# A change to a kernel

A Trainium2 kernel in raw Bass. Each change is traced through the code before it is run; then its result is given, and at the end why.

## The inputs

From the reference program:

~~~python
kernel_name = 'mk_xattn_ffn_d1_seqx_r4_475a6a'
~~~

The reference program's inputs, by name, type and shape:

~~~text
x: float32 [2, 512, 512]
ctx_2048: float32 [2, 1024, 512]
L0_xattn_q_w: float32 [512, 512]
L0_xattn_q_b: float32 [512]
L0_xattn_k_w: float32 [512, 512]
L0_xattn_k_b: float32 [512]
L0_xattn_v_w: float32 [512, 512]
L0_xattn_v_b: float32 [512]
L0_xattn_k_img_w: float32 [512, 512]
L0_xattn_k_img_b: float32 [512]
L0_xattn_v_img_w: float32 [512, 512]
L0_xattn_v_img_b: float32 [512]
L0_xattn_o_w: float32 [512, 512]
L0_xattn_o_b: float32 [512]
L0_xattn_norm_q_w: float32 [512]
L0_xattn_norm_k_w: float32 [512]
L0_xattn_norm_k_img_w: float32 [512]
L0_ffn_in_gamma: float32 [512]
L0_ffn_in_beta: float32 [512]
L0_ffn_agg_w: float32 [512, 512]
L0_ffn_agg_b: float32 [512]
L0_ffn_pn_gamma: float32 [512]
L0_ffn_pn_beta: float32 [512]
L0_ffn_d1_w: float32 [512, 2048]
L0_ffn_d1_b: float32 [2048]
L0_ffn_d2_w: float32 [2048, 512]
L0_ffn_d2_b: float32 [512]
L0_ffn_bc_w: float32 [512, 512]
L0_ffn_bc_b: float32 [512]
L0_ffn_gate_w: float32 [512, 512]
L0_ffn_gate_b: float32 [512]
L0_ffn_out_gamma: float32 [512]
L0_ffn_out_beta: float32 [512]
~~~

## The kernel

This version passes the check below. Parts that the changes do not touch are left out, as marked.

~~~python
from contextlib import ExitStack
import numpy as np
import concourse.bass as bass
from concourse import mybir
F32 = mybir.dt.float32
F32R = mybir.dt.float32r
ALU = mybir.AluOpType
ACT = mybir.ActivationFunctionType
AX = mybir.AxisListType
P = 128
D = 512
KC = D // P
NB = 2
TOK = 512
KEYS = 1024
IMG = 257
IMG_CHUNK = IMG // P
NH = 16
HD = D // NH
HPG = P // HD
NG = NH // HPG
QH = TOK // 2
NU = 2 * NB * NG
CH = KEYS // P
PAIRS = 6
NP = 4
ORDER = (3, 4, 5, 6, 7, 2, 0, 1)
N_ADDED = 5
HALF_1_DONE = 1 + max(ORDER.index(c) for c in range(4, 8))
NX = 4
XS = 6
# ... lines 32 to 39 stand in the diff
K_STEPS = 4
O_AT = ((38, 40), (67, 66), (101, 102))
EPS_LN = 1e-5
EPS = 1e-6
SCALE = 1.0 / float(np.sqrt(np.float32(HD)))
COLS = ['L0_xattn_q_b', 'L0_xattn_k_b', 'L0_xattn_k_img_b', 'L0_xattn_norm_q_w', 'L0_xattn_norm_k_w',
        'L0_xattn_norm_k_img_w', 'L0_xattn_v_b', 'L0_xattn_v_img_b', 'L0_ffn_in_gamma', 'L0_ffn_in_beta',
        'L0_ffn_pn_gamma', 'L0_ffn_pn_beta']
# ... lines 48 to 56 stand in the diff
def make_plan():
    plan = []
    add = lambda *e: plan.append(e)
    def proj(tile, ocs=range(KC)):
        kind = TILES[tile]
        for oc in ocs:
            for piece in range(2 if kind[0] == 'k' and kind[2] == 0 else 1):
                add('proj', tile, oc, piece)
    def v(b, chunks):
        for c in chunks:
            if c == IMG_CHUNK:
                add('vimg', b)
                add('vstore', b, c)
            add('v', b, c)
            add('vstore', b, c if c < IMG_CHUNK else c + 1)
    split = lambda name: add('split', SPLIT_OF[name])
    for kc in range(KC):
        add('split', 2 * kc)
        add('split', 2 * kc + 1)
        add('k01', kc)
    add('consts')
    split('c00')
    split('wki')
    proj(0)
    proj(1, (0,))
    split('wvi')
    proj(1, (1,))
    split('wv')
    add('sumsq', 0)
    proj(1, (2, 3))
    add('xstat', 1)
    add('xnorm', 1)
    for c in range(4):
        v(0, (c,))
        add('norm', 0, c)
        if c == 1:
            split('wq')
        if c == 1:
            add('sumsq', 1)
    v(0, (4,))
    add('xstat', 0)
    add('norm', 1, 0)
    v(0, (5,))
# ... lines 100 to 146 left out
    before = {0: (('norm', 4, 1), ('load_v', 0), ('load_v', 1)), 1: (('sumsq', 5), ('norm', 4, 2)), 2: (('norm', 4, 3), ('norm', 5, 0)),
              3: (('norm', 5, 1), ('norm', 5, 2)), 4: (('norm', 5, 3), ('load_k', 2, 1), ('load', 2))}
    for c in range(CH):
# ... lines 150 to 153 left out
        if c == 3:
            add('maxes', 0)
        if c == 5:
            add('shift', 0)
        if c == 6:
            add('spread', 0)
    ahead = 8 + LEAD
    extra, post = {}, {}
    def at(step, *e):
        extra.setdefault(step, []).append(e)
        if e[0] == 'ch_stat':
            post.setdefault(step, []).append(('ch_rstd', e[1]))
    def behind(step, *e):
        post.setdefault(step, []).append(e)
    def summed(step, *e):
        behind(step, *e)
        behind(step, 'ch_stat', e[1] + 3 if e[0] == 'ch_sum' else 2)
        at(step + 1, 'ch_rstd', e[1] + 3 if e[0] == 'ch_sum' else 2)
    at(67, 'ch_row')
    at(69, 'ch_stat', 0)
    at(70, 'ch_ln', 0)
    at(70, 'ch_stat', 1)
    at(71, 'ch_ln', 1)
    at(72, 'ch_turn', 0)
    for k in range(K_STEPS):
        s = 8 * (9 + k)
        if k == 0:
            summed(s + 1, 'ch_agg', 0)
        behind(s + 2, 'ch_ln', 2 + k)
        at(s + 3, 'ch_copy', 2 + k)
        at(s + 4, 'ch_turn', 1 + k)
        for kc in range(KC):
            at(s + 5, 'ch_d1', k, kc)
        at(s + 6, 'ch_gelu', k)
        at(s + 7, 'ch_hT', k)
        for m in range(KC):
            at(s + 8, 'ch_d2', k, m)
        if k < K_STEPS - 1:
            summed(s + 9, 'ch_sum', k)
        else:
            behind(s + 9, 'ch_sum', k)
            behind(s + 9, 'ch_copy', 3 + k)
    s = 8 * (9 + K_STEPS) + 2
# ... lines 197 to 216 stand in the diff
                behind(O_AT[k][n], 'o', k, n)
            else:
                extra.setdefault(O_AT[k][n], []).insert(0, ('o', k, n))
    assert max(extra) < 8 * NU
    values = 0
    def loads(r):
        if r % 8 == 5 and r // 8 + 3 < NU:
            add('load_k', r // 8 + 3, 1)
        if r % 8 == 0 and r > 0 and r // 8 + 2 < NU:
            add('load', r // 8 + 2)
        if r % 8 == 1 and r // 8 + 1 < NU and r > 8:
            add('load_v', r // 8 + 1)
    def value_products(end):
        nonlocal values
        while values < end:
            add('PV', values)
            values += 1
            if values % 8 == 0:
                u = values // 8 - 1
                if u not in FOLDED or values // 8 in PAIRED:
                    add('sums', u)
                add('attn', u)
                if u not in FOLDED and values // 8 not in PAIRED:
                    add('attn_log', u)
                    add('attn_exp', u)
    def fillers(r):
        if r == 2:
            add('late', r)
        elif r == 10:
            add('phase2')
        elif r % 8 == 7 and 2 <= r // 8 < XS + 2:
            add('bias', r // 8 - 2)
        elif r in LATE_AT:
            add('late', 3 + LATE_AT.index(r))
        for e in extra.get(r, []):
            plan.append(e)
    def maxima(t):
        if t % 8 == 0 and t // 8 <= NU:
            add('maxes', t // 8 - 1)
        if t < 8 * NU:
            add('S1', t)
    r = 0
    while r < 8 * NU + 2:
        t = r + ahead
        if r // 8 in PAIRED:
            add('S2', r)
            if r % 8 == 2 and r > 8:
                add('attn_log', r // 8 - 1)
            loads(r)
            maxima(t)
            maxima(t + 1)
            add('S2', r + 1)
            if r % 8 == 2 and r > 8:
                add('attn_exp', r // 8 - 1)
            loads(r + 1)
            if t % 8 == 0 and t <= 8 * NU:
                add('shift', t // 8 - 1)
                add('spread', t // 8 - 1)
            value_products(r)
            fillers(r)
            fillers(r + 1)
            if r % 8 == 4 and r > 8:
                add('weigh', r // 8 - 1)
            plan += post.get(r, []) + post.get(r + 1, [])
            r += 2
            continue
        if r < 8 * NU:
            add('S2', r)
            if t % 8 == 1 and t <= 8 * NU + 1:
                add('shift', t // 8 - 1)
            loads(r)
        value_products(min(r, 8 * NU))
        if r % 8 == 1 and r // 8 - 1 in FOLDED:
            add('sums', r // 8 - 1)
            add('attn_log', r // 8 - 1)
        if r % 8 == 2 and r // 8 - 1 in FOLDED:
            add('attn_exp', r // 8 - 1)
        if t % 8 == 0 and t // 8 <= NU:
            add('maxes', t // 8 - 1)
        fillers(r)
        if r % 8 == (3 if r // 8 - 1 in FOLDED else 1) and 8 < r < 8 * NU:
            add('weigh', r // 8 - 1)
        if t < 8 * NU:
            add('S1', t)
        if t % 8 == 1 and t <= 8 * NU + 1:
# ... lines 302 to 308 stand in the diff
TILE_TOKENS = (0, 1, 1, 0, 1, 0)
PIECES = [(n, kc) for kc in range(KC) for n in ('c01', 'wk')]
SPLITS = [n for n, kc in PIECES] + ['c00', 'wki', 'wvi', 'wv', 'wq', 'c10', 'c11a', 'c11b']
# ... lines 312 to 318 stand in the diff
def build(nc, T, out):
    plan = make_plan()
    jobs = [e for e in plan if e[0] in JOBS and not (e[0] in ('ch_d1', 'ch_d2') and e[2] < KC - 1)
            and not (e[0] == 'f_gate' and e[2] == 0)]
    for n, e in enumerate(plan):
        if e[0] in ('ch_d1', 'ch_d2', 'f_gate') and e[2] == 0:
            end = plan.index((e[0], e[1], 1 if e[0] == 'f_gate' else KC - 1))
            within = [x for x in plan[n:end] if x[0] in JOBS and x[:2] != e[:2]]
            assert not within, within
    job_at = {e: n for n, e in enumerate(jobs)}
    in_plan = {e: n for n, e in enumerate(plan)}
    last_v = job_at[('v', 1, CH - 1)]
    n_s1 = sum(in_plan[e] < in_plan[('S1', 0)] for e in jobs)
    bank_of = [n % 8 if n < n_s1 else SHARED_BANK if n > last_v or e[0] == 'shift' else 3 + (n - n_s1) % 4 for n, e in enumerate(jobs)]
    for n, e in enumerate(jobs):
        if e[0] == 'ch_d1' or e[0] == 'ch_turn' and 1 <= e[1] <= K_STEPS:
            bank_of[n] = SUM_BANK
    tile_bank = {n: n % 3 for n in range(2 * (8 + LEAD))}
    tile_after = {n: ('tile', n - 3) for n in range(3, 2 * (8 + LEAD))}
    job_after = {}
    free = [SHARED_BANK, 0, 1, 2]
    user = {SHARED_BANK: ('job', job_at[('shift', 0)])}
    user.update({n % 3: ('tile', n) for n in range(2 * (8 + LEAD) - 3, 2 * (8 + LEAD))})
    step = 0
    def take(banks, who):
        bank = next(b for b in free if b in banks)
        free.remove(bank)
        free.append(bank)
        was, user[bank] = user[bank], who
        return bank, was
    for e in plan:
        if e[0] == 'S2':
            step = e[1]
        paired = step // 8 in PAIRED
        if e[0] == 'S1' and e[1] >= 8 + LEAD:
            for n in (2 * e[1], 2 * e[1] + 1):
                tile_bank[n], tile_after[n] = take((0, 1, 2, SHARED_BANK) if paired else (0, 1, 2), ('tile', n))
        elif e in job_at and job_at[e] > last_v and bank_of[job_at[e]] != SUM_BANK and e != ('shift', 0):
            n = job_at[e]
            late = in_plan[e] > in_plan[('S1', 8 * NU - 1)] and (n - 1 in job_after or e[0].startswith('f_'))
            bank_of[n], job_after[n] = take((0, 1, 2, SHARED_BANK) if paired or late else (SHARED_BANK,), ('job', n))
    def adds_before(u):
        return sum(N_ADDED - 1 + (v in FOLDED) for v in range(u))
    def emptied(n):
        eng = JOBS[jobs[n][0]]
        return eng, sum(JOBS[e[0]] == eng for e in jobs[:n + 1])
# ... lines 365 to 382 left out
    with ctx:
        base = (nc.sbuf_base + 63) // 64 * 64
        KB_ = 1024
# ... lines 386 to 440 left out
        pair0 = sb("pair0", [P, 2 * QH], F32, arena + 43 * KB_)
        pair1 = sb("pair1", [P, 2 * QH], F32, rest + 20 * KB_ + 512)
        d2 = sb("d2", [P, HID // P, D], F32, arena + 65 * KB_)
        wbuf = sb("wbuf", [P, KC, D], F32, rest)
        o = rest + 8 * KB_
        chx = sb("chx", [32, D], F32, o)
        th = sb("th", [32, D], F32, o + 2 * KB_)
        hb = sb("hb", [P, D], F32, o + 4 * KB_)
        hT = sb("hT", [P, KC, P], F32, o + 6 * KB_)
        tT = sb("tT", [P, KC, 32], F32, o + 8 * KB_)
        x2e = sb("x2e", [P, 8 - XS, D], F32, arena)
        x2n = sb("x2n", [P, NX, D], F32, arena + 4 * KB_)
        wg = sb("wg", [P, KC, D], F32, arena + 65 * KB_)
        gbias = sb("gbias", [P, D], F32R, arena + 12 * KB_)
        onesr = sb("onesr", [P, P], F32R, arena + 14 * KB_)
        xTt = sb("xTt", [P, 2, 2, KC, P], F32R, arena + 24 * KB_)
        g_parts = sb("g_parts", [P, 2, KC, D], F32R, arena + 73 * KB_)
        zt = sb("zt", [P, NX, D], F32, arena + 16 * KB_)
        attT = sb("attT", [P, NG, QH], F32, rest + 16 * KB_ + 512)
        bcb1 = sb("bcb1", [P, D], F32, rest + 20 * KB_ + 512)
        x2s = sb("x2s", [P, XS, D], F32, rest + 22 * KB_ + 512)
        def residual(f):
            return x2s[:, f, :] if f < XS else x2e[:, f - XS, :]
        psum = ctx.enter_context(nc.psum_tensor("psum", [P, 8, 512], F32))
        score2 = psum[:, 4:6, :].rearrange("p b n -> p (b n)")
        kscr = nc.dram_tensor("kscr", (2, NB, D, KEYS), F32).ap()
        iscr = nc.dram_tensor("iscr", (4 * HPG, HPG, KEYS), F32).ap()
        qscr = nc.dram_tensor("qscr", (2, 2, D, NB * QH), F32).ap()
        vscr = nc.dram_tensor("vscr", (NB, CH + 1, P, D), F32).ap()
        def sem(name):
            return ctx.enter_context(nc.semaphore(name))
        const_loaded = sem("const_loaded")
        rows_loaded = sem("rows_loaded")
        ind_copied = sem("ind_copied")
        ind_placed = [sem(f"ind_placed{i}") for i in range(3)]
        x_loaded = [sem(f"x_loaded{i}") for i in range(2)]
        piece_loaded = [sem(f"piece_loaded{i}") for i in range(len(PIECES))]
        in_loaded = {n: sem("loaded_" + n) for n in SPLITS[len(PIECES):]}
        hi_done = sem("hi_done")
        lo_done = sem("lo_done")
        x_mean = sem("x_mean")
        x_rstd = sem("x_rstd")
        xn_done = sem("xn_done")
# ... lines 484 to 491 stand in the diff
        hl_stored = [sem(f"hl_stored{i}") for i in range(2)]
        v_stored = [sem(f"v_stored{i}") for i in range(4)]
        q_loaded = [sem(f"q_loaded{i}") for i in range(3)]
        k_loaded = [[sem(f"k{half}_loaded{i}") for i in range(3)] for half in range(2)]
        v_loaded = [sem(f"v_loaded{i}") for i in range(2)]
        s1_done = sem("s1_done")
        max_done = sem("max_done")
        negm_done = sem("negm_done")
        negm_order = sem("negm_order")
        s2_done = sem("s2_done")
        exp2_done = sem("exp2_done")
        pv_done = sem("pv_done")
        pv_emptied = sem("pv_emptied")
        sum_logged = sem("sum_logged")
        rsum_done = sem("rsum_done")
        added_done = sem("added_done")
        attn_mult = sem("attn_mult")
        attn_done = sem("attn_done")
        act_order = sem("act_order")
        dve_order = sem("dve_order")
        pool_order = sem("pool_order")
        qw_ready = sem("qw_ready")
        ones_ready = sem("ones_ready")
        res_loaded, res2_loaded = sem("res_loaded"), sem("res2_loaded")
        res_ready = sem("res_ready")
        late_loaded = {n: sem("loaded_" + n) for n in ('wg', 'd1', 'd2')}
        wo_loaded, w_loaded = sem("wo_loaded"), sem("w_loaded")
        chx_zero = sem("chx_zero")
        row_loaded = sem("row_loaded")
        ch_stats = sem("ch_stats")
        ch_rstd = sem("ch_rstd")
        ch_summed = sem("ch_summed")
        ch_norm = sem("ch_norm")
        gelu_in = sem("gelu_in")
        gelu_done = sem("gelu_done")
        tb_ready = sem("tb_ready")
        f_stats = sem("f_stats")
        f_rstd = sem("f_rstd")
        x2_stats = sem("x2_stats")
# ... lines 531 to 537 stand in the diff
        mix_done = sem("mix_done")
        x2b_ready = sem("x2b_ready")
        out_ready = sem("out_ready")
        out_stored = sem("out_stored")
        pieces_before = [sum(len(pieces(t)) for t in range(n)) * KC for n in range(7)]
        def stores_of(tiles):
            return 16 * (4 * tiles // 2)
        def v_stores(slot, chunks):
            return 16 * ((chunks - slot + 3) // 4)
        n_const, n_rows = 2, 1 + 3 + 4 + 2
        tok_of = {('k', 0, 0): 'c00', ('k', 0, 1): 'c01', ('k', 1, 0): 'c10', ('k', 1, 1): 'c11b'}
        def last_job(test):
            return max(n for n, e in enumerate(jobs) if test(e))
        last_q = [last_job(lambda e: e[0] == 'proj' and e[1] == 3 - h) for h in range(2)]
        def split_parts(i):
            name = SPLITS[i]
            if i < len(PIECES):
                kc = PIECES[i][1]
                if name == 'wk':
                    return w_in['wk'][:, kc, :], w_parts['wk'][:, 0, kc, :], w_parts['wk'][:, 1, kc, :], piece_loaded[i]
                return c_in['c01'][:, kc, :], token_parts[0][:, 0, kc, :], token_parts[0][:, 1, kc, :], piece_loaded[i]
            if name[0] == 'w':
                return w_in[name][:], w_parts[name][:, 0], w_parts[name][:, 1], in_loaded[name]
            if name[:3] == 'c11':
                kc = slice(0, 2) if name[3] == 'a' else slice(2, 4)
                return c_in['c11'][:, kc, :], token_parts[0][:, 0, kc, :], token_parts[0][:, 1, kc, :], in_loaded[name]
            return c_in[name][:], token_parts[1][:, 0], token_parts[1][:, 1], in_loaded[name]
        last_k = last_job(lambda e: e[0] == 'proj')
        def ctx_of(name):
            c0 = int(name[1]) * KEYS + int(name[2]) * 512
            return T['ctxT'].rearrange("(k p) n -> p k n", p=P)[:, :, c0:c0 + 512]
        def x2n_of(f):
            return (x2n_done, f + 1) if f < XS else (x2n_last, f - XS + 1)
        block = ctx.enter_context(nc.Block())
        @block.sync
        def _(sp):
            x_t = T['x'].rearrange("b (q p) d -> p b q d", p=P)
            def load_w(name):
                sp.dma_start(w_in[name][:], T[name].rearrange("(k p) n -> p k n", p=P)).then_inc(in_loaded[name], 16)
            def load_c(name):
                sp.dma_start(c_in[name][:], ctx_of(name)).then_inc(in_loaded[name], 16)
            def load_x(h):
                for b in range(NB):
                    sp.dma_start(xin[:, 4 * h + 2 * b:4 * h + 2 * b + 2, :], x_t[:, b, 2 * h:2 * h + 2, :]).then_inc(x_loaded[h], 16)
# ... lines 582 to 592 left out
            for i, n in enumerate(('d2_b', 'agg_b', 'bc_b')):
# ... lines 594 to 607 left out
            def vstore(b, c):
                i = (CH + 1) * b + c
                n = job_at[('vimg', b)] if c == IMG_CHUNK else job_at[('v', b, c - (c > IMG_CHUNK))]
                sp.wait_ge(emptied_by['act'], emptied(n)[1])
# ... lines 612 to 681 left out
            def ch_row():
                sp.wait_ge(emptied_by['dve'], emptied(job_at[('o', 1, 1)])[1])
# ... lines 684 to 686 left out
            def f_out(f):
# ... lines 688 to 691 left out
            steps = {'norm': norm, 'vstore': vstore, 'load_k': load_k, 'load_q': load_q, 'load': load, 'load_v': load_v, 'phase2': phase2,
                     'ch_row': ch_row, 'f_out': f_out}
            for e in plan:
                if e[0] in steps:
                    steps[e[0]](*e[1:])
            sp.wait_ge(out_stored, 16 * 8)
        @block.tensor
        def _(pe):
            def open_bank(n):
# ... lines 701 to 703 left out
                elif m is not None:
                    eng, count = emptied(m)
                    pe.wait_ge(emptied_by[eng], count)
# ... lines 707 to 730 left out
            def proj(tile, oc, piece):
# ... lines 732 to 737 left out
                if oc == 0 and piece == 0:
                    if kind[0] == 'q':
                        pe.wait_ge(emptied_by['dve'], emptied(job_at[('xT', kind[1], 3)])[1])
# ... lines 741 to 765 left out
            def bank_before_attention(bank):
                eng, count = emptied(before_in_bank(bank, last_v + 1))
                pe.wait_ge(emptied_by[eng], count)
            def S1(t):
# ... lines 770 to 776 left out
                for qt in range(2):
# ... lines 778 to 782 left out
                    else:
                        eng, count = emptied(tile_after[n][1])
                        pe.wait_ge(emptied_by[eng], count)
                    pe.matmul(psum[:, tile_bank[n], :], qst[0:96, slot, jj, qt * P:(qt + 1) * P],
                              kst[0:96, slot, jj, half * 512:(half + 1) * 512], start=True, stop=True).then_inc(s1_done, 1)
            def S2(r):
# ... lines 789 to 794 left out
                if c == 0:
                    pe.wait_ge(shift_written, u + 1)
# ... lines 797 to 847 left out
            def shift(u):
                ps = open_bank(job_at[('shift', u)])
# ... lines 850 to 863 left out
            def ch_turn(i):
                ps = open_bank(job_at[('ch_turn', i)])
                src = chx
                if i == 1 + K_STEPS:
                    pe.wait_ge(emptied_by['act'], emptied(job_at[('ch_sum', K_STEPS - 1)])[1])
# ... lines 869 to 884 left out
            def ch_d1(k, kc):
                ps = psum[:, SUM_BANK, :]
                if kc == 0:
                    open_bank(job_at[('ch_d1', k, KC - 1)])
                    pe.wait_ge(attn_done, 9 + k)
                    pe.wait_ge(emptied_by['dve'], emptied(job_at[('ch_turn', 1 + k)])[1])
                    if k == 0:
                        pe.wait_ge(late_loaded['d1'], 64)
                for j in range(4):
                    mm = pe.matmul(ps[32 * j:32 * j + 32, :], tT[:, kc, :], d1[:, kc, 512 * j:512 * (j + 1)],
                                   start=(kc == 0), stop=(kc == KC - 1))
                if kc == KC - 1:
                    mm.then_inc(job_done, 1)
            def ch_hT(k):
                ps = open_bank(job_at[('ch_hT', k)])
                pe.wait_ge(gelu_done, k + 1)
                for m in range(4):
                    mm = pe.transpose(ps[:, m * P:(m + 1) * P], hb[:, m * P:(m + 1) * P], ident[:, :])
                mm.then_inc(job_done, 1)
            def ch_d2(k, j):
                ps = psum[:, SHARED_BANK, :]
                if j == 0:
                    open_bank(job_at[('ch_d2', k, KC - 1)])
                    pe.wait_ge(emptied_by['act'], emptied(job_at[('ch_hT', k)])[1])
                    if k == 0:
                        pe.wait_ge(late_loaded['d2'], 64)
                for m in range(4):
                    mm = pe.matmul(ps[32 * m:32 * m + 32, :], hT[:, m, 32 * j:32 * j + 32], d2[:, 4 * j + m, :],
                                   start=(j == 0), stop=(j == 3))
                if j == KC - 1:
                    mm.then_inc(job_done, 1)
            def ch_sum(k):
                ps = open_bank(job_at[('ch_sum', k)])
                pe.wait_ge(emptied_by['act'], emptied(job_at[('ch_d2', k, KC - 1)])[1])
                pe.wait_ge(rows_loaded, 16 * n_rows)
                pe.matmul(ps[0:32, :], sel[:, :], hb[:, :], start=True, stop=True).then_inc(job_done, 1)
            def ch_bc():
                ps = open_bank(job_at[('ch_bc',)])
                pe.wait_ge(w_loaded, 16 * 3)
                thin(ps, wbuf)
            def ch_spread(b):
                ps = open_bank(job_at[('ch_spread', b)])
                pe.wait_ge(emptied_by['dve'], emptied(job_at[('ch_bc',)])[1])
                pe.matmul(ps, ident[0:32, b:b + 1].to_broadcast([32, P]), chx[:, :], start=True, stop=True).then_inc(job_done, 1)
            def f_turn(f):
                ps = open_bank(job_at[('f_turn', f)])
                pe.wait_ge(*x2n_of(f))
                for kc in range(KC):
                    mm = pe.transpose(ps[:, kc * P:(kc + 1) * P], x2n[:, f % NX, kc * P:(kc + 1) * P], ident[:, :])
                mm.then_inc(job_done, 1)
            def f_gate(f, half):
# ... lines 936 to 942 stand in the diff
                if f == 0:
                    pe.wait_ge(g_lo, 2 * half + 2)
                for kc in (2 * half, 2 * half + 1):
                    for a, b in ((0, 0), (0, 1), (1, 0)):
                        mm = pe.matmul(ps, xTt[:, f % 2, a, kc, :], g_parts[:, b, kc, :], start=False, stop=(kc == KC - 1 and a == 1))
                if half == 1:
                    mm.then_inc(job_done, 1)
            steps = {'k01': k01, 'xT': xT, 'proj': proj, 'sumsq': sumsq, 'v': v, 'vimg': vimg, 'S1': S1, 'S2': S2, 'PV': PV,
                     'sums': sums, 'shift': shift, 'o': o, 'ch_turn': ch_turn, 'ch_agg': ch_agg, 'ch_d1': ch_d1, 'ch_hT': ch_hT,
                     'ch_d2': ch_d2, 'ch_sum': ch_sum, 'ch_bc': ch_bc, 'ch_spread': ch_spread, 'f_turn': f_turn,
                     'f_gate': f_gate}
            for e in plan:
                if e[0] in steps:
                    steps[e[0]](*e[1:])
        @block.scalar
        def _(act):
            for kc in range(KC):
                act.dma_start(w_in['wk'][:, kc, :], T['wk'][kc * P:(kc + 1) * P, :]).then_inc(piece_loaded[2 * kc + 1], 16)
            def late_ctx():
                act.wait_ge(job_done, last_q[0] + 1)
                for name, kc in (('c11a', slice(0, 2)), ('c11b', slice(2, 4))):
                    act.dma_start(c_in['c11'][:, kc, :], ctx_of('c11')[:, kc, :]).then_inc(in_loaded[name], 16)
            links = [0]
            def link(ins):
                links[0] += 1
                ins.then_inc(act_order, 1)
                act.wait_ge(act_order, links[0])
            def rstd(dst, var, eps):
                link(act.activation(dst, var, ACT.Ln, bias=eps))
                return act.activation(dst, dst, ACT.Exp, scale=-0.5)
            def split(i):
                src, hi, _, loaded = split_parts(i)
                act.wait_ge(loaded, 16)
                if SPLITS[i] == 'c10':
                    act.wait_ge(job_done, last_q[1] + 1)
                act.activation(hi, src, ACT.Copy).then_inc(hi_done, 1)
            def xstat(h):
                act.wait_ge(x_mean, 2 - h)
                rstd(rs[:, 4 * h:4 * h + 4], mv[:, 4 * h:4 * h + 4, 1], epsln[:, 0:1]).then_inc(x_rstd, 1)
            def xT(h, n):
                job = job_at[('xT', h, n)]
                act.wait_ge(job_done, job + 1)
                src = psum[:, bank_of[job], :].rearrange("p (k n) -> p k n", k=KC)
                act.wait_ge(job_done, job_at[('v', 0, CH - 1 if h == 0 else 3)] + 1)
                act.copy(token_parts[h][:, 0, :, n * P:(n + 1) * P], src).then_inc(xhi_done, 1)
            def proj(tile, oc, piece):
# ... lines 989 to 1001 left out
                act.activation(sq4[:, oc, k0:k1], src, ACT.Square, bias=b).then_inc(emptied_by['act'], 1)
            def sumsq(tile):
# ... lines 1004 to 1008 left out
                n = emptied(job)[1]
                act.activation(r, psum[:, bank_of[job], :], ACT.Ln, bias=epsf[:, 0:1]).then_inc(emptied_by['act'], 1)
                act.wait_ge(emptied_by['act'], n)
                act.activation(r, r, ACT.Exp, scale=-0.5).then_inc(rms_done, 1)
            def fill_vbuf(i, job, scale):
# ... lines 1014 to 1016 left out
                act.activation(vbuf[:, i % 4, :], psum[:, bank_of[job], :], ACT.Copy, scale=scale).then_inc(emptied_by['act'], 1)
# ... lines 1018 to 1047 left out
            def spread(u):
                slot = pair_slot(u, 0)[0]
                job = job_at[('shift', u)]
                rows_of = slice(96, 96 + 4 * HPG)
                act.wait_ge(job_done, job + 1)
                act.copy(qst[rows_of, slot:slot + 2].rearrange("p a b n -> p (a b) n"),
                         psum[rows_of, bank_of[job], 0:QH].rearrange("p (o n) -> p o n", o=1).to_broadcast([4 * HPG, 4, QH])).then_inc(shift_written, 1)
# ... lines 1055 to 1057 left out
            def ch_copy(i):
                act.wait_ge(ch_summed, K_STEPS) if i == 2 + K_STEPS else act.wait_ge(ch_norm, i + 1)
                act.copy(th[:, :], psum[0:32, bank_of[raw_row_job(i)], :]).then_inc(emptied_by['act'], 1)
            def ch_hT(k):
                job = job_at[('ch_hT', k)]
                act.wait_ge(job_done, job + 1)
                act.copy(hT[:].rearrange("p k n -> p (k n)"), psum[:, bank_of[job], :]).then_inc(emptied_by['act'], 1)
            def ch_d2(k, j):
# ... lines 1066 to 1069 left out
                act.copy(hb[:, :], psum[:, bank_of[job], :]).then_inc(emptied_by['act'], 1)
# ... lines 1071 to 1074 left out
            def f_terms():
                act.wait_ge(x2_stats, XS)
                rstd(xterms[:, 0, 0:XS], mv[:, 0:XS, 1], epsln[:, 0:1]).then_inc(x2_rstd, 1)
            def x_stat(f):
                act.wait_ge(x2_stats, f + 1)
                rstd(xterms[:, 0, f:f + 1], mv[:, f, 1:2], epsln[:, 0:1]).then_inc(x2_rstd, 1)
            def f_norm(f):
# ... lines 1082 to 1086 left out
            def f_turn(f):
                job = job_at[('f_turn', f)]
                act.wait_ge(job_done, job + 1)
                if f == 0:
                    act.wait_ge(gbias_ready, 1)
                act.copy(xTt[:, f % 2, 0].rearrange("p k n -> p (k n)"), psum[:, bank_of[job], :]).then_inc(xt_hi, 1)
            def g_split(kc):
                act.wait_ge(late_loaded['wg'], 16)
                act.activation(g_parts[:, 0, kc, :], wg[:, kc, :], ACT.Copy).then_inc(g_hi, 1)
            def f_exp(f):
                z = zt[:, f % NX, :]
                act.wait_ge(emptied_by['dve'], emptied(job_at[('f_gate', f, 1)])[1])
                act.activation(z, z, ACT.Exp, scale=-1.0).then_inc(z_exp, 1)
            def f_sig(f):
# ... lines 1101 to 1104 left out
            def f_stat2(f):
# ... lines 1106 to 1109 left out
            steps = {'late_ctx': late_ctx, 'split': split, 'xstat': xstat, 'xT': xT, 'proj': proj, 'sumsq': sumsq, 'v': v, 'vimg': vimg, 'attn': attn,
                     'S2': S2, 'ch_rstd': ch_rstd_of, 'ch_gelu': ch_gelu, 'ch_copy': ch_copy, 'ch_hT': ch_hT, 'ch_d2': ch_d2, 'f_terms': f_terms, 'f_norm': f_norm, 'f_turn': f_turn, 'g_split': g_split,
                     'f_exp': f_exp, 'f_sig': f_sig, 'f_stat2': f_stat2, 'x_stat': x_stat,
                     'spread': spread, 'attn_log': attn_log, 'attn_exp': attn_exp}
            for e in plan:
                if e[0] in steps:
                    steps[e[0]](*e[1:])
        @block.vector
        def _(dve):
# ... lines 1119 to 1145 left out
            def split(i):
                src, hi, lo, _ = split_parts(i)
                dve.wait_ge(hi_done, i + 1)
                dve.tensor_tensor(lo, src, hi, ALU.subtract).then_inc(lo_done, 1)
# ... lines 1150 to 1158 left out
            def xnorm(h):
                dve.wait_ge(x_mean, 2 - h)
                dve.wait_ge(x_rstd, 2 - h)
                for n in range(4):
                    i = 4 * h + n
                    dve.tensor_scalar(xin[:, i, :], xin[:, i, :], mv[:, i, 0:1], rs[:, i:i + 1], ALU.subtract, ALU.mult)\
                       .then_inc(xn_done, 1)
            def xT(h, n):
# ... lines 1167 to 1171 left out
                dve.tensor_tensor(dst[:, 1, :, cols], src, dst[:, 0, :, cols], ALU.subtract).then_inc(emptied_by['dve'], 1)
            def norm(tile, oc):
# ... lines 1174 to 1183 left out
                dve.tensor_tensor(hl[:, n % 2, 1, :], x, hl[:, n % 2, 0, :], ALU.subtract).then_inc(norm_done, 1)
# ... lines 1185 to 1197 left out
            def maxes(u):
# ... lines 1199 to 1207 left out
                with nc.allow_low_precision(reason="the difference of two f32 values is exact here; it is stored as the low part"):
                    dve.tensor_reduce(negm[:, :, 96 + 2 * HPG:96 + 4 * HPG], negp[:], AX.X, ALU.add).then_inc(negm_done, 1)
            def weigh(u):
# ... lines 1211 to 1221 left out
            def o(k, n):
# ... lines 1223 to 1226 left out
                dve.tensor_tensor(residual(f), psum[:, bank_of[job], :], residual(f), ALU.add).then_inc(emptied_by['dve'], 1)
                dve.wait_ge(emptied_by['dve'], emptied(job)[1])
# ... lines 1229 to 1237 left out
            def ch_ln(i):
                dve.wait_ge(ch_stats, i + 1)
                dve.wait_ge(ch_rstd, i + 1)
                dve.tensor_scalar(chx[:, :], chx[:, :] if i < 2 else raw_row(i), cmv[0:32, 0:1], crs[0:32, 0:1], ALU.subtract, ALU.mult)\
                   .then_inc(ch_norm, 1)
            def ch_turn(i):
# ... lines 1244 to 1252 left out
                ins.then_inc(emptied_by['dve'], 1)
# ... lines 1254 to 1256 left out
                    ins = dve.tensor_tensor(dst[:, cols], psum[32 * j:32 * j + 32, bank, 0:P], chrow[row:row + 32, cols], ALU.add)
                return ins
            def ch_agg(_):
                job = job_at[('ch_agg', 0)]
                dve.wait_ge(job_done, job + 1)
                link(gather(raw_row(2), bank_of[job], 32))
            def ch_d1(k, kc):
                if kc < KC - 1:
                    return
                job = job_at[('ch_d1', k, KC - 1)]
                dve.wait_ge(job_done, job + 1)
                dve.tensor_tensor(hb[:, :], psum[:, bank_of[job], :], d1b[:, :], ALU.add).then_inc(gelu_in, 1)
                dve.wait_ge(gelu_in, k + 1)
                dve.engine_nop().then_inc(emptied_by['dve'], 1)
            def ch_sum(k):
                job = job_at[('ch_sum', k)]
                dve.wait_ge(tb_ready, k + 1)
                dve.wait_ge(job_done, job + 1)
                dve.tensor_tensor(raw_row(3 + k), raw_row(3 + k), th[:, :], ALU.add).then_inc(ch_summed, 1)
                dve.wait_ge(ch_summed, k + 1)
            def ch_bc():
                job = job_at[('ch_bc',)]
                dve.wait_ge(job_done, job + 1)
                gather(chx, bank_of[job], 64).then_inc(emptied_by['dve'], 1)
            def ch_spread(b):
                job = job_at[('ch_spread', b)]
                dve.wait_ge(job_done, job + 1)
                dve.tensor_copy((bcb0, bcb1)[b][:, :], psum[:, bank_of[job], :]).then_inc(emptied_by['dve'], 1)
            def f_terms():
                tiles = slice(0, XS)
                dve.wait_ge(x2_rstd, 1)
                dve.scalar_tensor_tensor(xterms[:, 1, tiles], mv[:, tiles, 0], -1.0, xterms[:, 0, tiles], ALU.mult, ALU.mult).then_inc(x2_terms, 1)
            def f_gate(f, half):
                if half == 0:
                    return
                job = job_at[('f_gate', f, 1)]
                if f >= NX:
                    dve.wait_ge(out_ready, f - NX + 1)
                dve.wait_ge(job_done, job + 1)
                z = zt[:, f % NX, :]
                dve.tensor_scalar(z, psum[:, bank_of[job], :], -41.0, None, ALU.max).then_inc(emptied_by['dve'], 1)
            def g_bias():
                dve.wait_ge(job_done, job_at[('ch_d1', K_STEPS - 1, KC - 1)] + 1)
                dve.memset(onesr[:, :].bitcast(F32), 1.0)
# ... lines 1301 to 1314 stand in the diff
                dve.tensor_scalar(x2n[:, f % NX, :], residual(f), mv[:, f, 0:1], xterms[:, 0, f:f + 1], ALU.subtract, ALU.mult)\
                   .then_inc(x2n_last, 1)
            def f_mix(f):
                if f not in MIX_DVE:
                    return
                h, b, _ = unit(NG * (f // 2))
                z = zt[:, f % NX, :]
                dve.wait_ge(gate_done, f + 1)
                dve.wait_ge(*x2n_of(f))
                link(dve.tensor_tensor(z, z, (bcb0, bcb1)[b][:, :], ALU.mult))
                link(dve.tensor_tensor(z, z, x2n[:, f % NX, :], ALU.add))
            def f_stat2(f):
                if f not in MIX_DVE:
                    dve.wait_ge(mix_done, f + 1 - sum(m < f for m in MIX_DVE))
                stats(zt[:, f % NX, :], fst[:, f % 2, :], fmv[:, f % 2, :]).then_inc(f_stats, 1)
            def f_out(f):
                z = zt[:, f % NX, :]
                dve.wait_ge(f_stats, f + 1)
                link(dve.scalar_tensor_tensor(z, z, fmv[:, f % 2, 0:1], rows[:, R_OG, :], ALU.subtract, ALU.mult))
                dve.wait_ge(f_rstd, f + 1)
                dve.wait_ge(x2b_ready, f + 1)
                dve.scalar_tensor_tensor(residual(f), z, frs[:, f % 2:f % 2 + 1], residual(f), ALU.mult, ALU.add).then_inc(out_ready, 1)
# ... lines 1337 to 1343 stand in the diff
                    steps[e[0]](*e[1:])
        @block.gpsimd
        def _(pool):
            links = [0]
            def link(ins):
                links[0] += 1
                ins.then_inc(pool_order, 1)
                pool.wait_ge(pool_order, links[0])
            for dst, src in ((colp[:], T['cols']), (ident[:, :], T['ident'])):
                pool.dma_start(dst, src).then_inc(const_loaded, 16)
            pool.dma_start(iscr, T['ind']).then_inc(ind_copied, 16)
            def sumsq(tile):
                for oc in range(1, KC):
                    pool.wait_ge(emptied_by['act'], emptied(job_at[('proj', tile, oc, len(pieces(tile)) - 1)])[1])
                    if oc == 1 and tile >= 1:
                        pool.wait_ge(job_done, job_at[('sumsq', tile - 1)] + 1)
                    first = sq4[:, 0, :] if oc == 1 else ssum[:, :]
                    pool.tensor_tensor(ssum[:, :], first, sq4[:, oc, :], ALU.add).then_inc(sumsq_added, 1)
                    if oc < KC - 1:
                        pool.wait_ge(sumsq_added, (KC - 1) * tile + oc)
            def load_res(f):
                h, b, _ = unit(NG * (f // 2))
                pool.dma_start(residual(f), T['x'][b, (2 * h + f % 2) * P:(2 * h + f % 2 + 1) * P, :]).then_inc(res2_loaded, 16)
            def add_o_bias(f):
                pool.tensor_tensor(residual(f), residual(f), rows[:, R_O, :], ALU.add).then_inc(res_ready, 1)
            def ch_hT(k):
                if k == K_STEPS - 1:
                    pool.wait_ge(job_done, job_at[('ch_d1', k, KC - 1)] + 1)
                    for f in range(XS, 8):
                        load_res(f)
            def ch_sum(k):
                if k == K_STEPS - 1:
                    pool.wait_ge(job_done, job_at[('ch_d2', k, KC - 1)] + 1)
                    pool.dma_start(wg[:], T['wg'].rearrange("(k p) n -> p k n", p=P)).then_inc(late_loaded['wg'], 16)
            def res2():
                load_w(4)
                pool.wait_ge(res2_loaded, 16 * (8 - XS))
                for f in range(XS, 8):
                    add_o_bias(f)
            def load_w(i):
                name, reader = (None, ('agg', ('o', 1, 0)), ('wo', ('ch_agg', 0)), ('bc', ('o', 2, 1)), ('wo', ('ch_bc',)))[i]
                pool.wait_ge(job_done, job_at[reader] + 1)
                pool.dma_start(wbuf[:], T[name].rearrange("(k p) n -> p k n", p=P)).then_inc(w_loaded, 16)
# ... lines 1387 to 1391 left out
            def PV(r):
                u, c = r // 8, r % 8
                if c == N_ADDED + 2 and u in FOLDED:
# ... lines 1395 to 1402 left out
                    for n, pair in enumerate((pair0, pair1)):
# ... lines 1404 to 1433 left out
            def ch_d1(k, kc):
                if kc > 0:
                    return
                pool.wait_ge(emptied_by['act'], emptied(raw_row_job(2 + k))[1])
# ... lines 1438 to 1441 left out
            def f_norm(f):
                pool.wait_ge(*x2n_of(f))
                pool.tensor_tensor(residual(f), residual(f), rows[:, R_OB, :], ALU.add).then_inc(x2b_ready, 1)
            def f_mix(f):
# ... lines 1446 to 1450 left out
                if f < 2:
                    pool.wait_ge(emptied_by['dve'], emptied(job_at[('ch_spread', 1)])[1])
                link(pool.tensor_tensor(z, z, (bcb0, bcb1)[b][:, :], ALU.mult))
                pool.tensor_tensor(z, z, x2n[:, f % NX, :], ALU.add).then_inc(mix_done, 1)
            steps = {'sumsq': sumsq, 'late': late, 'bias': bias, 'ch_hT': ch_hT, 'ch_sum': ch_sum, 'res2': res2, 'ch_d1': ch_d1, 'ch_ln': ch_ln, 'o': o, 'PV': PV, 'f_norm': f_norm,
                     'f_mix': f_mix, 'x_norm': f_norm}
            for e in plan:
                if e[0] in steps:
                    steps[e[0]](*e[1:])
# ... lines 1460 to 1489 left out
~~~

## The check

Each version is built for the chip and then run in the instruction-level simulator with its race detector on. The run must end, and the outputs must be finite and agree with the reference within bounds. A version can fail by a data race, a semaphore race, a deadlock, NaN or inf, wrong values, a read of memory that it has not written, or a refusal by the build. The simulator fills memory that was never written with NaN and refuses most reads of bytes that still belong to an earlier tile.

## Change 1, to the kernel above

~~~diff
--- before.py
+++ after.py
@@ -32,8 +32,8 @@
 FOLDED = range(0, 7)
 LATE_AT = (21, 29, 37, 45, 53, 61, 65, 69)
 MIX_DVE = (7,)
-MIX_LATE = (0, 0, 0, 0, 0)
-F_AT = (110, 114, 117, 120, 124)
+F_AT = ((110, 111, 112, 113, 114, 115, 116, 116, 118, 119), (112, 115, 116, 117, 118, 119, 120, 120, 122, 123),
+        (116, 119, 120, 121, 122, 123, 124, 124, 126), (120, 123, 124, 125, 126), (124,))
 LEAD = 4
 PAIRED = range(0, 8)
 HID = 2048
@@ -48,9 +48,10 @@
 QB, KB, KIB, NQ, NK, NKI, VB, VIB, ING, INB, PNG, PNB = range(len(COLS))
 ROWS = ['L0_xattn_o_b', 'L0_ffn_gate_b', 'L0_ffn_out_gamma', 'L0_ffn_out_beta']
 R_O, R_GATE, R_OG, R_OB = range(4)
-TAIL = [('f_norm', 5), ('f_gate', 4, 0), ('f_gate', 4, 1), ('f_turn', 5), ('weigh', NU - 1), ('f_exp', 4), ('f_sig', 4), ('f_stat2', 3), ('f_out', 3),
-        ('o', 3, 0), ('f_mix', 4), ('x_stat', 6), ('x_norm', 6), ('o', 3, 1), ('f_turn', 6), ('x_stat', 7), ('x_norm', 7), ('f_stat2', 4),
-        ('f_gate', 5, 0), ('f_gate', 5, 1), ('f_exp', 5), ('f_sig', 5), ('f_mix', 5), ('f_turn', 7), ('f_out', 4),
+TAIL = [('f_norm', 5), ('f_exp', 3), ('f_sig', 3), ('f_turn', 4), ('f_mix', 3), ('weigh', NU - 1), ('f_low', 4), ('f_stat2', 3), ('f_out', 2), ('f_out', 3),
+        ('f_gate', 4, 0), ('f_gate', 4, 1), ('f_turn', 5), ('o', 3, 0), ('f_exp', 4), ('f_sig', 4), ('f_low', 5),
+        ('x_stat', 6), ('x_norm', 6), ('f_mix', 4), ('o', 3, 1), ('f_turn', 6), ('f_low', 6), ('x_stat', 7), ('x_norm', 7), ('f_stat2', 4),
+        ('f_gate', 5, 0), ('f_gate', 5, 1), ('f_exp', 5), ('f_sig', 5), ('f_mix', 5), ('f_turn', 7), ('f_low', 7), ('f_out', 4),
         ('f_gate', 6, 0), ('f_gate', 6, 1), ('f_exp', 6), ('f_sig', 6), ('f_mix', 6), ('f_stat2', 5),
         ('f_gate', 7, 0), ('f_gate', 7, 1), ('f_exp', 7), ('f_sig', 7), ('f_out', 5), ('f_stat2', 6), ('f_mix', 7), ('f_stat2', 7),
         ('f_out', 6), ('f_out', 7)]
@@ -197,20 +198,19 @@
     behind(s, 'ch_turn', 1 + K_STEPS)
     behind(s + 1, 'ch_bc')
     s += 4
-    at(s, 'ch_spread', 0)
-    at(s + 1, 'ch_spread', 1)
+    at(s - 1, 'ch_spread', 0)
+    at(s, 'ch_spread', 1)
     at(s, 'res2')
     for kc in range(KC):
         at(s - 2 + kc, 'g_split', kc)
+        at(s - 1 + kc, 'g_low', kc)
     at(s - 4, 'g_bias')
-    at(s, 'f_terms')
-    for f in range(5):
-        s = F_AT[f]
-        for n, e in ((1, ('f_norm', f)), (2, ('f_turn', f)), (3, ('f_gate', f, 0)), (4, ('f_gate', f, 1)),
-                     (5, ('f_exp', f)), (6, ('f_sig', f)), (6 + MIX_LATE[f], ('f_mix', f)), (8, ('f_stat2', f)), (9, ('f_out', f))):
-            if s + n < 8 * NU - 1:
-                older = extra.setdefault(s + n, [])
-                older.insert(1 if e == ('f_gate', f, 1) and older[:1] == [('f_gate', f, 0)] else 0, e)
+    at(109, 'f_terms')
+    for f, steps in enumerate(F_AT):
+        for e, step in zip((('f_norm', f), ('f_turn', f), ('f_low', f), ('f_gate', f, 0), ('f_gate', f, 1),
+                            ('f_exp', f), ('f_sig', f), ('f_mix', f), ('f_stat2', f), ('f_out', f)), steps):
+            older = extra.setdefault(step, [])
+            older.insert(1 if older and older[0][0] == 'f_gate' else 0, e)
     for k in range(3):
         for n in range(2):
             if (k, n) == (2, 0):
@@ -302,7 +302,7 @@
             add('spread', t // 8 - 1)
         plan += post.get(r, [])
         r += 1
-    plan += TAIL
+    plan += [e for e in TAIL if e not in plan]
     assert len(plan) == len(set(plan))
     return plan
 TILES = [('k', 0, 1), ('k', 0, 0), ('q', 1), ('q', 0), ('k', 1, 0), ('k', 1, 1)]
@@ -312,7 +312,7 @@
 SPLIT_OF = {n: i for i, n in enumerate(SPLITS)}
 JOBS = {'xT': 'dve', 'proj': 'act', 'sumsq': 'act', 'v': 'act', 'vimg': 'act', 'shift': 'shift', 'o': 'dve',
         'ch_turn': 'dve', 'ch_agg': 'act', 'ch_d1': 'dve', 'ch_hT': 'act', 'ch_d2': 'act', 'ch_sum': 'act',
-        'ch_bc': 'dve', 'ch_spread': 'dve', 'f_turn': 'dve', 'f_gate': 'dve'}
+        'ch_bc': 'dve', 'ch_spread': 'dve', 'f_turn': 'low', 'f_gate': 'dve'}
 PV_BANK = 3
 SUM_BANK = 6
 SHARED_BANK = 7
@@ -484,8 +484,9 @@
         xhi_done = sem("xhi_done")
         job_done = sem("job_done")
         shift_written = sem("shift_written")
+        xt_hi, xt_low = sem("xt_hi"), sem("xt_low")
         sums_done = sem("sums_done")
-        emptied_by = {'act': sem("emptied_by_act"), 'dve': sem("emptied_by_dve"), 'shift': shift_written}
+        emptied_by = {'act': sem("emptied_by_act"), 'dve': sem("emptied_by_dve"), 'shift': shift_written, 'low': xt_low}
         sumsq_added = sem("sumsq_added")
         rms_done = sem("rms_done")
         norm_done = sem("norm_done")
@@ -531,7 +532,6 @@
         x2_rstd = sem("x2_rstd")
         x2_terms = sem("x2_terms")
         g_hi, g_lo, gbias_ready = sem("g_hi"), sem("g_lo"), sem("gbias_ready")
-        xt_hi = sem("xt_hi")
         x2n_done, x2n_last = sem("x2n_done"), sem("x2n_last")
         z_exp = sem("z_exp")
         gate_done = sem("gate_done")
@@ -936,7 +936,7 @@
                 ps = psum[:, bank_of[job_at[('f_gate', f, 1)]], :]
                 if half == 0:
                     open_bank(job_at[('f_gate', f, 1)])
-                    pe.wait_ge(emptied_by['dve'], emptied(job_at[('f_turn', f)])[1])
+                    pe.wait_ge(xt_low, f + 1)
                     if f == 0:
                         pe.wait_ge(gbias_ready, 1)
                     pe.matmul(ps, onesr[:, :], gbias[:, :], start=True, stop=False)
@@ -1301,14 +1301,14 @@
                 link(dve.tensor_scalar(gbias[:, :], rows[:, R_GATE, :], 1.0 / 64, None, ALU.mult))
                 dve.scalar_tensor_tensor(gbias[64:P, :], rows[64:P, R_GATE, :], 1.0 / 64, gbias[64:P, :], ALU.mult, ALU.subtract)\
                    .then_inc(gbias_ready, 1)
-            def g_split(kc):
+            def g_low(kc):
                 dve.wait_ge(g_hi, kc + 1)
                 dve.tensor_tensor(g_parts[:, 1, kc, :], wg[:, kc, :], g_parts[:, 0, kc, :], ALU.subtract).then_inc(g_lo, 1)
-            def f_turn(f):
+            def f_low(f):
                 job = job_at[('f_turn', f)]
                 dve.wait_ge(xt_hi, f + 1)
                 dve.tensor_tensor(xTt[:, f % 2, 1].rearrange("p k n -> p (k n)"), psum[:, bank_of[job], :],
-                                  xTt[:, f % 2, 0].rearrange("p k n -> p (k n)"), ALU.subtract).then_inc(emptied_by['dve'], 1)
+                                  xTt[:, f % 2, 0].rearrange("p k n -> p (k n)"), ALU.subtract).then_inc(xt_low, 1)
             def x_norm(f):
                 dve.wait_ge(x2_rstd, f - XS + 2)
                 dve.wait_ge(mix_done, f - NX + 1)
@@ -1337,7 +1337,7 @@
             steps = {'consts': consts, 'split': split, 'xstat': xstat, 'xnorm': xnorm, 'xT': xT, 'norm': norm, 'S1': S1, 'maxes': maxes, 'weigh': weigh,
                      'o': o, 'ch_stat': ch_stat, 'ch_ln': ch_ln, 'ch_turn': ch_turn, 'ch_agg': ch_agg,
                      'ch_d1': ch_d1, 'ch_sum': ch_sum, 'ch_bc': ch_bc,
-                     'ch_spread': ch_spread, 'f_terms': f_terms, 'f_gate': f_gate, 'g_bias': g_bias, 'g_split': g_split, 'f_turn': f_turn,
+                     'ch_spread': ch_spread, 'f_terms': f_terms, 'f_gate': f_gate, 'g_bias': g_bias, 'g_low': g_low, 'f_low': f_low,
                      'f_stat2': f_stat2, 'f_out': f_out, 'x_norm': x_norm, 'f_mix': f_mix}
             for e in plan:
                 if e[0] in steps:
~~~

### Trace

1. Hunks in the diff's order.
   - `F_AT` becomes explicit step tuples for each f, and `MIX_LATE` goes.
   - `TAIL` is reordered and gains `f_low` and the f=2..4 leftovers.
   - `ch_spread` moves to 109/110 and `f_terms` to 109. A separate `g_low` runs at 109..112. Insertion into `extra` changes.
   - `plan += [e for e in TAIL if e not in plan]`.
   - `f_turn` jobs are now emptied by `'low'`, whose semaphore is `xt_low`. PE `f_gate` waits on `xt_low`.
   - DVE `g_split`/`f_turn` are renamed `g_low`/`f_low`, the latter incrementing `xt_low`, and the dispatch dict follows.

2. Plan completeness. `F_AT` lists 10, 10, 9, 5 and 1 steps. Still missing are out 2; exp, sig, mix, stat2 and out of 3; and everything of f=4 but its norm. `TAIL` holds each of these once, plus f=5..7. Its names do not repeat and the filter drops any already planned, so `len(plan) == len(set(plan))` holds. The largest step is 126, below 128.

3. Lists by hand, with the rule `insert(1 if older and older[0][0] == 'f_gate' else 0, e)`.
   - 109: ch_spread 0, g_low 0, g_split 1, f_terms.
   - 110: norm 0, ch_spread 1, res2, g_low 1, g_split 2.
   - 111: turn 0, g_low 2, g_split 3.
   - 112: norm 1, low 0, g_low 3.
   - 113 and 114: the two halves of gate 0.
   - 115: turn 1, exp 0.
   - 116: norm 2, low 1, mix 0, sig 0.
   - 118: gate(1,1), stat2 0.
   - 126: gate(3,1), stat2 2.

   Does a job fall between two gate halves, tripping `assert not within`? Between 117 and 118 come only `spread`, S2 and PV entries; shift 15 is added ahead of the fillers of 117. The pairs 113/114, 121/122 and 125/126 also hold no job.

4. Mix 0 stands before sig 0 in the plan. They run on gpsimd and scalar. ACT at 116 does norm 2 then sig 0, neither of which needs mix 0, so gpsimd only stalls until the gate is ready.

5. ch_spread 0 at 109 is the new crossing. With `ahead` = 12, r=109 gives t=121, so `shift` 14 precedes the fillers and `spread` 14 follows them. Both jobs use bank 7. `open_bank` of ch_spread 0 must wait for `shift_written` 15, which ACT supplies later in the plan. Can that close a cycle? ACT's entries at 109 ahead of `spread` are S2, g_split 1 and f_terms. g_split needs `late_loaded['wg']`, loaded at gpsimd's ch_sum 3 (step 105). f_terms needs `x2_stats` 6, whose last o is at 102. `spread` itself needs only shift's `job_done`, issued earlier on PE. No cycle: PE stalls, ACT frees the bank, PE goes on.

6. Banks. Last S1 (127) is at r=115, after that step's fillers, so turn 1 still takes bank 7. Call the banks of tiles 253, 254 and 255 b, c and a. Then the free list runs b, 7, c, a. Shift 15 takes b; gate 1 takes 7 (former user turn 1, emptied by low 1 at 116). Turn 2 takes c, gate 2 a, turn 3 b (shift 15, emptied by spread at 117), gate 3 7. In the tail: turn 4 c, gate 4 a, turn 5 b, o(3,0) 7, o(3,1) c, turn 6 a, gate 5 b (low 5 is earlier), turn 7 7, gate 6 c, gate 7 a (low 6 is earlier). Every former user is emptied earlier in the plan. The tile branch of `open_bank` is left out.

7. Counts. `emptied` for turn f counts `'low'` jobs, giving f+1. Low entries run 112, 116, 120, 124, then 4 to 7 in the tail, so `xt_low` reaches f+1 exactly at low f. Removing turn from `'dve'` lowers later dve counts, and the matching increment left `emptied_by['dve']` with it, so `f_exp` waits for the right gate.

8. PSUM collision in a turn bank: ACT copies it, then DVE subtracts after `dve.wait_ge(xt_hi, f + 1)`. PE reuses the bank only after `xt_low`. The Trainium skill's PSUM page makes two engines on one bank and quadrant a collision; these waits keep all three apart. For the gate, waiting on `xt_low` also covers the ACT half, since low follows `xt_hi`.

9. `xTt` slot reuse: turn f overwrites the slot of f-2 after `job_done` of turn f. In PE order gate 0 (114) precedes turn 2 (119), gate 1 (118) turn 3 (123), gate 2 (122) turn 4, gate 3 turn 5, gate 4 turn 6, gate 5 turn 7. The skill's tensor engine page says matmuls complete in program order, so the count covers those reads.

10. `x2n` and `zt`. x_norm 6 waits for `mix_done` 3 and x_norm 7 for 4; mixes 0 to 3 precede them in the plan. ACT's f_norm body is left out. Norm 4 at 124 follows mix 0 (116), and norm 5 in the tail follows mix 1 (120), so waits on those would be met. DVE gate 4 needs `out_ready` 1 (out 0 at 119), gate 5 two (123), gate 6 three, gate 7 four. The tail has out 2 and out 3 ahead of gate 4, so DVE cannot block on its own future.

11. `fst`/`fmv` have two slots. Does stat2 3 before out 2 clobber anything? It writes slot 1, last read by out 1 (123); out 2 reads slot 0. Stat2 4 follows out 2, stat2 5 follows out 3, stat2 6 follows out 4, stat2 7 follows out 5. Two pending stats also occurred with 6 and 7 in the old tail. ACT's f_stat2 body is left out; even a wait there on out 2 would be met, as of ACT's f_stat2 results out 2 needs only `f_rstd` 3.

12. Early writes. `f_norm` 0 is now at 110, in front of res2 on gpsimd. It needs `x2n_done` 1, which does not come from res2. `x2n`, `gbias` and `xTt` share the arena with older tiles. ACT's turn 0 waits for `gbias_ready`, and DVE's f_terms follows g_bias (106), which waits for ch_d1's last job. `bcb1` aliases `pair1`, used by units 0 to 6 only, long before 110. `bcb0`'s address is left out. `g_low` waits for `g_hi` per kc, and the gate waits for `g_lo` 2 and 4.

13. Tail cycles. DVE runs weigh, low 4, stat2 3, out 2, out 3, gate 4, o(3,0), low 5, x_norm 6, o(3,1), low 6, x_norm 7, stat2 4, gate 5, low 7. Low 6 needs turn 6, which needs x_norm 6, earlier. x_stat 6 and 7 on ACT follow their o. Low 7 needs ACT's turn 7 behind sig 5, which needs gate 5, earlier. No loop appears.

14. Weighing: no fault follows from the printed lines. The riskiest new point is ch_spread 0 sharing bank 7 with shift 14 at step 109; `spread`'s `.then_inc(shift_written, 1)`, depending on nothing later, closes it. What remains is unseen aliasing of `bcb0` and the left-out ACT waits. The forecast is a pass.

Verdict before the run: it passes the check (chance of passing: 85 in 100).

### Result

The version passed the check.

## Why change 1 passed

A near version deadlocked:

~~~text
DeadlockException: Deadlock detected!
simulate(): machine quiescent with 18 timeline(s) still parked — deadlock:
  core 0 I-3801: parked on SemWait { wait: SyncWait { sync_type: semaphore, id: 133, ant_name: Some("xt_low"), wait_mode: sem_ge_imm, wait_value: Some(1), wait_reg: None }, receive_overhead_ns: 12 }
  core 0 I-499: parked on SemWait { wait: SyncWait { sync_type: semaphore, id: 163, ant_name: Some("pv_done"), wait_mode: sem_ge_imm, wait_value: Some(112), wait_reg: None }, receive_overhead_ns: 0 }
[cut]
~~~

From that version to this one:

~~~diff
--- before.py
+++ after.py
@@ -199,6 +199,6 @@
     behind(s + 1, 'ch_bc')
     s += 4
-    at(s, 'ch_spread', 0)
-    at(s + 1, 'ch_spread', 1)
+    at(s - 1, 'ch_spread', 0)
+    at(s, 'ch_spread', 1)
     at(s, 'res2')
     for kc in range(KC):
~~~

The fragile place is the order of `ch_spread` 1 against turn 0 in bank 7. While S1 products remain, from step 64 on (`PAIRED` covers steps 0 to 63), late jobs outside `SUM_BANK` get `(SHARED_BANK,)`, so each opens bank 7 after its predecessor's reader has finished. This change splits turn 0's reader off: `f_turn` 0 stands at 111, but its bank is freed only by `f_low` 0 at 112.

Here `at(s, 'ch_spread', 1)`, with s = 110, puts that job before turn 0. Bank 7 then passes from `ch_spread` 0 (109) to `ch_spread` 1 (110), turn 0 (111), and gate 0 (113/114). From `ch_spread` 1 on, each predecessor's reader stands earlier in the plan.

In the near version `at(s + 1, 'ch_spread', 1)` lands on 111, and `f_turn` 0, inserted at index 0, goes ahead of it. PE must then see `xt_low` 1 before opening bank 7 for `ch_spread` 1. DVE must finish `ch_spread` 1, which waits on that job's `job_done`, before reaching `f_low` 0, the only source of that 1. The cycle follows from the code.

I-3801, waiting for `xt_low` at 1, is likely that PE wait. The `pv_done` 112 wait fits PE held at 111, if each PV counts once, since PV 111 is issued at 112.

The trace in hindsight. The forecast was right. Steps 5, 6 and 13 carried it, but only partly on the real risk. Step 5 examined `ch_spread` 0 against shift 14. Step 6 began its bank ledger at turn 1, so the pair `ch_spread` 1 and turn 0 was never tested, though step 3 lists it in the safe order (110, then 111). Step 14 accordingly named another riskiest point.



Steps 6, 10 and 11 met left-out lines (`open_bank`'s tile branch, ACT's `f_norm` and `f_stat2`), and step 12 the address of `bcb0`; step 12 also took the source of `x2n_done` on trust. The pass settles these for the simulator only; a chip run is not run.

To carry over. When the release of a shared PSUM bank is moved to a later plan entry, as `f_low` is here, check that no job between the producer and that entry takes the same bank and is read by the same engine that must issue the release.
